# Quantised graph layer followed by two graph attention layers with top-p selection

A Trainium2 kernel in raw Bass, and a series of changes to it. Each change is traced through the code, then its result is given.

Layer 0 normalises and quantises `x`, multiplies it by the quantised weights, and aggregates it with 16 adjacency tiles, each split into an fp16 high and low part in `AT`. Two stages follow: the tensor engine forms logits, the scalar engine fills `E` with exponentials, and the vector engine searches each row for the threshold `THR` that keeps a top-p mass of 0.9 (`first_guess`, `search`, `settle`, `keep`). Kept rows are transposed into `ET` for further products, while SP streams tiles between DRAM and SBUF. Each engine runs its own instruction stream, and named semaphores order them. Within the vector engine, `Chain` counts instructions on `c_dve`: `ct` waits for everything counted so far, apart from the last `behind` instructions, while `ct.free` only adds to the count.

## The inputs

The reference program's inputs, by name, type and shape:

~~~text
x: float32 [2048, 512]
adj: float32 [2048, 2048]
L0_gnn_adj_scaling_factor: float32 []
L0_gnn_weight: float32 [512, 512]
L0_gnn_wgt_alpha: float32 []
L0_gnn_act_alpha: float32 []
L0_gnn_act_alpha2: float32 []
L1_gnn_W1: float32 [512, 64]
L1_gnn_W2: float32 [64, 64]
L1_gnn_W3: float32 [512, 64]
L1_gnn_U1_0: float32 [512, 512]
L1_gnn_U1_1: float32 [512, 512]
L1_gnn_U2_0: float32 [512, 512]
L1_gnn_U2_1: float32 [512, 512]
L1_gnn_gamma: float32 [512]
L1_gnn_beta: float32 [512]
~~~

## The kernel

This version passes the check below. Parts that the changes do not touch are left out, as marked.

~~~python
import numpy as np
import concourse.bass as bass
from concourse import mybir
from contextlib import ExitStack
F32, F16, I32 = mybir.dt.float32, mybir.dt.float16, mybir.dt.int32
ALU, ACT, AX = mybir.AluOpType, mybir.ActivationFunctionType, mybir.AxisListType
P = 128
N, D, DA = 2048, 512, 64
T = N // P
KC = D // P
G = 4
NG = T // G
CH = 512
NC = N // CH
ROUND = 12582912.0
EPS = 1e-5
SX, SW, SA, SV = 2.0 ** 10, 2.0 ** 8, 2.0 ** 10, 2.0 ** 8
SE = 2.0 ** 13
E_TOP = 1.001
TOP_P = 0.9
Z_P, PHI_P = 1.2816, 0.1755
SEARCH = (5, 4)
E_LOW = 2.0 ** -15
BISECT = 42
NEVER = 0
OVERSHOOT = 1.2
NEAR = 0.75
TINY = 1e-30
BELOW = float(np.uint32(0xBFFFFFFF).view(np.float32))
ABOVE = float(np.uint32(0x3FFFFFFF).view(np.float32))
WIN = 8
(U, D_, HI, DHI, UP, DP, LO, DLO, DU, DD, WU, WD, R0, R1, S0, S1, B0, B1, F_, TGT, THR, MEAN, MSQ, VAR, SIG, LNU,
 A1, A2, BAD, DEN, FLIP, RS) = range(32)
OPEN = 1
R_GROUPS = 3
R_BEHIND = 2
R_FIRST = T - R_GROUPS * (G // 2) - R_BEHIND
RUN = 4
R_HI = 2 + 2 * T
R_ALL = R_HI + T
R_CUTS = (0, 4, 18, 25, 29, 43, R_ALL)
class Chain:
    def __init__(self, eng, sem, base=0):
        self.eng, self.sem, self.base, self.n = eng, sem, base, 0
    def __call__(self, ins, behind=0):
        self.n += 1
        ins.then_inc(self.sem, 1)
        self.eng.wait_ge(self.sem, self.base + self.n - behind)
    def free(self, ins):
        self.n += 1
        ins.then_inc(self.sem, 1)
def build(nc, x, adjT, scal, w, W1T, W2, W3, U10, U11, U20, U21, gamma, beta, out):
    ctx = ExitStack()
    with ctx:
        def sb(name, shape, dt):
            return ctx.enter_context(nc.sbuf_tensor(name, shape, dt))
        def bank(name):
            return ctx.enter_context(nc.psum_tensor(name, [P, CH], F32))
        def sem(name):
            return ctx.enter_context(nc.semaphore(name))
        def dram(name, shape, dt):
            return nc.dram_tensor(name, shape, dt, kind="Internal").ap()
# ... lines 63 to 68 left out
        x1_d = dram("x1_d", [T, P, D], F32)
        u21_d = dram("u21_d", [P, KC, 2, D], F16)
        XR = sb("XR", [P, T, 2, D], F16)
        VR = sb("VR", [P, T, 2, D], F16)
        x_all = XR[:, :, :, :].rearrange("p t h d -> p t (h d)").bitcast(F32)
        E = sb("E", [P, 2 * G, N], F32)
        Phh = sb("Phh", [P, N], F16)
        Plz = sb("Plz", [P, N], F16)
        Khl = sb("Khl", [P, 2, N], F16)
        ET = sb("ET", [P, 2, T, P], F16)
        AT = sb("AT", [P, 2, T, P], F16)
        WS = sb("WS", [P, N], F32)
        UW = sb("UW", [P, KC, 2, D], F16)
        WPK = sb("WPK", [P, KC, 2, 2, P], F16)
        gam = sb("gam", [P, D], F32)
        bet = sb("bet", [P, D], F32)
        XF = sb("XF", [P, D], F32)
        XHL = sb("XHL", [P, 2, D], F16)
        XT = sb("XT", [P, 2, KC, P], F16)
        PKf = sb("PKf", [P, 2 * P], F32)
        UO = sb("UO", [P, D], F32)
        RT = sb("RT", [P, D], F32)
        VHL = sb("VHL", [P, 2, D], F16)
        AD = sb("AD", [P, D], F32)
# ... lines 93 to 103 left out
        rinv = sb("rinv", [P, T], F32)
        rden = sb("rden", [P, 2 * G], F32)
        ls = sb("ls", [P, 2 * G, NC], F32)
        lq = sb("lq", [P, 2 * G, 2], F32)
        tot = sb("tot", [P, 2 * G], F32)
        nmx = sb("nmx", [P, 2 * G], F32)
        g4 = sb("g4", [P, 32, G], F32)
        gi2 = sb("gi2", [P, 4, G], I32)
        squares = sb("squares", [P, N // 2], mybir.dt.bfloat16)
        u0 = sb("u0", [P, G], F32)
        w8 = sb("w8", [P, G, WIN], F32)
        pre = sb("pre", [P, 2, G, 8 + 1 + WIN], F32)
        ge = sb("ge", [P, G, 1 + WIN], F32)
        h8 = sb("h8", [P, G, WIN], F32)
        flag = sb("flag", [P, 32], F32)
        fq = sb("fq", [P, 4], F32)
        frs = rstd
        ZT = Khl[:, 0, 0:2 * D].bitcast(F32)
        FIN = [(G * b, G * b + G) for b in range(NG - 1)] + [(T - G, T - 1), (T - 1, T)]
# ... lines 123 to 141 left out
        LB = [bank("LB0"), bank("LB1")]
        TB = [bank("TB0"), bank("TB1")]
        AB, RB, XB, UB = bank("AB"), bank("RB"), bank("XB"), bank("UB")
# ... lines 145 to 171 left out
        def weights_src(u):
            return u.rearrange("(k p) d -> p k d", p=P)
# ... lines 174 to 184 left out
        def r_of(g, p):
            return R_FIRST + g * (G // 2) + min(g, R_BEHIND) + p if g < R_GROUPS else None
        def nothing(s, g):
            pass
        @block.sync
        def _(sp):
# ... lines 191 to 197 left out
            sp.dma_start(w3s, W3.rearrange("(k p) d -> p k d", p=P)).then_inc(s_wsmall, 16)
            sp.dma_start(raw[:, 0, :], adjT[0]).then_inc(s_raw, 16)
            sp.dma_start(gam[:, :], gamma.partition_broadcast(P)).then_inc(s_gb, 16)
            sp.dma_start(bet[:, :], beta.partition_broadcast(P)).then_inc(s_gb, 16)
# ... lines 202 to 208 left out
            def l0_stores(t):
                sp.wait_ge(s_x1, t + 1)
                sp.dma_start(x1_d[t], X1T).then_inc(s_x1out, 16)
            def x_store(n, t):
                sp.wait_ge(s_xl, n + 1 + OPEN)
                sp.dma_start(x_parts[t], XHL[:, :, :]).then_inc(s_xout, 16)
            def post0_stores(t):
                x_store(t, t)
                sp.wait_ge(s_ue, t + 1 + OPEN)
                sp.dma_start(xu10_d[t], UO[:, :]).then_inc(s_uout, 16)
                sp.wait_ge(s_vl, t + 1 + OPEN)
                sp.dma_start(v_parts[t], VHL[:, :, :]).then_inc(s_vout, 16)
            def adj_in(t):
                sp.wait_ge(s_raw, 16 * t)
                sp.wait_ge(s_ah, t - 1)
                sp.wait_ge(s_al, t - 1)
                sp.dma_start(raw[:, t % 2, :], adjT[t]).then_inc(s_raw, 16)
            def at_out(t):
                sp.wait_ge(s_ah, t + 1)
                sp.wait_ge(s_al, t + 1)
                sp.dma_start(adj_parts[t], AT[:, :, :, :].rearrange("p h t c -> p h (t c)")).then_inc(s_atout, 16)
            adj_in(1)
            at_out(0)
            l0_stores(0)
            with sp.Fori(1, T - 1) as t:
                adj_in(t + 1)
                at_out(t)
                post0_stores(t - 1)
                l0_stores(t)
            at_out(T - 1)
            post0_stores(T - 2)
            l0_stores(T - 1)
            post0_stores(T - 1)
            def at_hi_in(s, t):
                sp.wait_ge(s_rh, t + s * T)
                sp.dma_start(AT[:, 0, :, :].rearrange("p t c -> p (t c)"), adj_parts[t, :, 0]).then_inc(s_atinh, 16)
            def at_lo_in(s, t):
                sp.wait_ge(s_r, t + s * T)
                sp.dma_start(AT[:, 1, :, :].rearrange("p t c -> p (t c)"), adj_parts[t, :, 1]).then_inc(s_atinl, 16)
            def ad_in(s, t):
                sp.wait_ge(s_rsum, t + s * T)
                sp.dma_start(AD[:, :], (z0_d if s else xu10_d)[t]).then_inc(s_adin, 16)
            def r_store(s, t):
                if s == 0:
                    sp.wait_ge(s_vl, t + T + 1 + OPEN)
                    sp.dma_start(v_parts[t], VHL[:, :, :]).then_inc(s_vout, 16)
                else:
                    sp.wait_ge(s_rsum, t + T + 1)
                    sp.dma_start(z1_d[t], RT[:, :]).then_inc(s_rout, 16)
            def r_tiles(s):
                at_hi_in(s, 0)
                at_lo_in(s, 0)
                ad_in(s, 0)
                with sp.Fori(1, R_FIRST + 1) as t:
                    at_hi_in(s, t)
                    at_lo_in(s, t)
                    ad_in(s, t)
                    r_store(s, t - 1)
            def z_in(t):
                sp.wait_ge(s_y, t + OPEN)
                sp.wait_ge(s_rout, 16 * t + 16 + OPEN)
                sp.dma_start(ZT, z1_d[t]).then_inc(s_zin, 16)
            def y_store(t):
                sp.wait_ge(s_y, t + 1 + OPEN)
                sp.dma_start(z1_d[t], UO[:, :]).then_inc(s_yout, 16)
            def z0_store(t):
                sp.wait_ge(s_ue, t + T + 1 + OPEN)
                sp.dma_start(z0_d[t], UO[:, :]).then_inc(s_uout, 16)
# ... lines 277 to 288 left out
            def fin_out(b):
                sp.wait_ge(s_res, b + 1)
                k = FIN[b][1] - FIN[b][0]
                y = fin_y[b % 2][:, 0:k, :] if b < len(FIN) - 1 else UO[:, :].unsqueeze(1)
                sp.dma_start(out[slice(*FIN[b])].rearrange("t p d -> p t d"), y).then_inc(s_out, 16)
# ... lines 294 to 325 left out
            def r_behind(s, r):
                at_hi_in(s, r + 1)
                at_lo_in(s, r + 1)
                ad_in(s, r + 1)
                r_store(s, r)
            for s in range(2):
                sp.wait_ge(s_vout, 16 * T * (s + 1) + OPEN)
                sp.wait_ge(s_xout, 16 * T * (s + 1))
                sp.wait_ge(s_uout, 16 * T * (s + 1) + OPEN)
                sp.wait_ge(s_atout, 16 * T)
                sp.wait_ge(s_x1out, 16 * T + OPEN)
                sp.wait_ge(s_u21out, 16)
# ... lines 338 to 353 left out
        def _(pool):
# ... lines 355 to 376 left out
            for n in range(4):
                pool.wait_ge(s_upart_h, n + 1)
                q.tensor_tensor(u_parts[n][:, :, 1, :], u_raw, u_parts[n][:, :, 0, :],
                                ALU.subtract).then_inc(s_upart_l, 1)
            def x_lo(n):
                pool.wait_ge(s_xf, n + 1)
                pool.wait_ge(s_xh, n + 1)
                q.tensor_tensor(XHL[:, 1, :], XF[:, :], XHL[:, 0, :], ALU.subtract).then_inc(s_xl, 1)
            def pk_lo(n, s, t, before, count):
                i = bass.ts(t, P)
                pool.wait_ge(s_pkc, n + 1 + OPEN)
                pool.wait_ge(before, count + OPEN)
                q.tensor_tensor(Plz[0:DA, i], PKf[0:DA, 0:P], Phh[0:DA, i], ALU.subtract).then_inc(s_pklo, 1)
                pool.wait_ge(s_pklo, 2 * n + 1 + OPEN)
                q.tensor_tensor(Khl[DA:P, s, i], PKf[DA:P, P:2 * P], Khl[DA:P, s, i], ALU.subtract).then_inc(s_pklo, 1)
                pool.wait_ge(s_pklo, 2 * n + 2 + OPEN)
            def v_lo(m):
                pool.wait_ge(s_vh, m + 1)
                q.tensor_tensor(VHL[:, 1, :], RT[:, :], VHL[:, 0, :], ALU.subtract).then_inc(s_vl, 1)
            def l0(t):
                pool.wait_ge(s_var, t + 1)
                q.tensor_tensor(sc[:, 14:15], sc[:, 13:14], powc[:, 0, 0:1], ALU.pow).then_inc(s_pow, 1)
# ... lines 399 to 407 left out
            def terms(s, g):
                pool.wait_ge(s_gvar, s * NG + g + 1)
                q.tensor_tensor(g4[:, SIG, :], g4[:, VAR, :], powc[:, 1, 0:G], ALU.pow).then_inc(s_gsig, 1)
            def r_sum(s, t):
                r = t + s * T
                pool.wait_ge(s_adin, 16 * r + 16)
                pool.wait_ge(s_re, r + 1 + OPEN)
                q.tensor_tensor(RT[:, :], RT[:, :], AD[:, :], ALU.add).then_inc(s_rsum, 1)
                if s == 0:
                    v_lo(T + r)
            def r_tiles(s):
                with pool.Fori(0, R_FIRST) as t:
                    r_sum(s, t)
# ... lines 421 to 441 left out
            def pairs(s, g):
                for i in range(G):
                    tile(s, g, i)
# ... lines 445 to 447 left out
        def _(pe):
# ... lines 449 to 451 left out
            pe.wait_ge(s_vmean, 1)
            mm(LB[0][:, 0:2], mean_w[:, :], sc[:, 5:7], start=True, stop=True).then_inc(s_wstat, 1)
            pe.wait_ge(s_wsmall, 48)
            for k in range(KC):
# ... lines 456 to 459 left out
            def xq_transposed(b, i):
                t = b * G + i
                pe.wait_ge(s_xq, b + 1)
                pe.wait_ge(s_xqTc, max(t - 1, 0) + OPEN)
                for k in range(KC):
                    ins = tr(TB[i % 2][:, :].bitcast(F16)[:, k * P:(k + 1) * P], xq[b % 2][:, i, k * P:(k + 1) * P], ident[:, :])
                ins.then_inc(s_xqT, 1)
            def xq_product(b, i):
                t = b * G + i
                pe.wait_ge(s_xqTc, t + 1 + OPEN)
                pe.wait_ge(s_mm1r, max(t - 1, 0) + OPEN)
                for k in range(KC):
                    ins = mm(banks[i % 2][:, :], XT[:, i % 2, k, :], wq[:, k, :], start=(k == 0), stop=(k == KC - 1))
                ins.then_inc(s_mm1, 1)
            for b in range(NG):
                xq_transposed(b, 0)
                for i in range(1, G):
                    xq_transposed(b, i)
                    xq_product(b, i - 1)
                xq_product(b, G - 1)
            def adj_product_hi(t):
                pe.wait_ge(s_ah, t + 1)
                pe.wait_ge(s_x1, t)
                for j in range(T):
                    mm(AB[:, :], AT[:, 0, j, :], sup[:, j, :], start=(j == 0), stop=False)
            def adj_product_lo(t, n=None):
                pe.wait_ge(s_al, t + 1)
                for j in range(T):
                    if j == T // 2 and n is not None:
                        x_rest(n)
                    mm(AB[:, :], AT[:, 1, j, :], sup[:, j, :], start=False, stop=(j == T - 1))
                pe.wait_ge(s_part, t + 1)
                mm(LB[0][:, 0:1], key_sums, powc[:, 1, 0:1], start=True, stop=True).then_inc(s_mm2, 1)
            def three(dst, hi, lo, whi, wlo, first=True, last=True):
                n = 0
                for a, b in ((hi, whi), (lo, whi), (hi, wlo)):
                    for k in range(KC):
                        i = mm(dst, a(k), b(k), start=(first and n == 0), stop=(last and n == 3 * KC - 1))
                        n += 1
                return i
            xh, xl = (lambda k: XT[:, 0, k, :]), (lambda k: XT[:, 1, k, :])
            def turned(bank, src):
                for k in range(KC):
                    i = mm(bank[:, k * P:(k + 1) * P], src(k), ident32[:, :], is_transpose=True,
                           start=(k == 0), stop=(k == KC - 1), skip_group_check=True)
                return i
            def less(bank, hi, unit):
                return mm(bank[:, :], unit[:, :], hi, start=False, stop=True, skip_group_check=True)
            def x_turned(n):
                pe.wait_ge(s_xf, n + 1)
                turned(XB, lambda k: XF[:, k * P:(k + 1) * P]).then_inc(s_xT, 1)
            def x_rest(n):
                pe.wait_ge(s_xTh, n + 1)
                less(XB, XT[:, 0, :, :].rearrange("p k c -> p (k c)"), minus).then_inc(s_xTs, 1)
            def pk_product(n):
                for w in range(2):
                    i = three(XB[:, w * P:(w + 1) * P], lambda k: WPK[:, k, w, 0, :], lambda k: WPK[:, k, w, 1, :], xh, xl)
                i.then_inc(s_pk, 1)
            def post0(n):
                pe.wait_ge(s_xTc, n + 1)
                pe.wait_ge(s_ue, n + OPEN)
                three(UB[:, :], xh, xl, lambda k: U10p[:, k, 0, :], lambda k: U10p[:, k, 1, :]).then_inc(s_u, 1)
                pe.wait_ge(s_ve, n + OPEN)
                three(RB[:, :], xh, xl, lambda k: U11p[:, k, 0, :], lambda k: U11p[:, k, 1, :]).then_inc(s_v, 1)
                pk_product(n)
            pe.wait_ge(s_sup, NG)
            adj_product_hi(0)
            adj_product_lo(0)
            pe.wait_ge(s_upart_h, 3)
            pe.wait_ge(s_upart_l, 3)
            pe.wait_ge(s_wpk, 8)
            with pe.Fori(1, T) as t:
                adj_product_hi(t)
                pe.wait_ge(s_pkc, t - 1 + OPEN)
                x_turned(t - 1)
                adj_product_lo(t, t - 1)
                post0(t - 1)
            pe.wait_ge(s_pkc, T - 1 + OPEN)
            x_turned(T - 1)
            x_rest(T - 1)
            post0(T - 1)
            def logits_chunk(s, gq, t, c):
                m = NC * (t + s * T) + c
                if gq:
# ... lines 544 to 549 left out
                mm(LB[c % 2][:, :], Phh[:, bass.ts(t, P)], keys, start=True, stop=False)
                mm(LB[c % 2][:, :], Plz[:, bass.ts(t, P)], keys, start=False, stop=True).then_inc(s_lf, 1)
            def logits(s, g):
                pe.wait_ge(s_pklo, 2 * T * (s + 1) + OPEN)
                if s + g == 0:
                    pe.wait_ge(s_x1, T)
                with pe.Fori(g * G, g * G + G) as t:
                    for c in range(NC):
                        logits_chunk(s, s * NG + g, t, c)
# ... lines 559 to 579 left out
            def r_tiles(s):
                pe.wait_ge(s_vr, 16 * (s + 1))
                with pe.Fori(0, R_FIRST) as t:
                    r_products(s, t, 0, R_ALL)
            def e_turned(qq, slot, c):
                m = NC * qq + c
                pe.wait_ge(s_kept, qq + 1)
                if m >= 2:
                    pe.wait_ge(s_et, m - 1 + OPEN)
                turned(TB[c % 2], lambda b: E[:, slot, c * CH + b * P:c * CH + (b + 1) * P]).then_inc(s_tf, 1)
            def e_rest(qq, c):
                pe.wait_ge(s_eh, NC * qq + c + 1)
                less(TB[c % 2], ET[:, 0, c * KC:(c + 1) * KC, :].rearrange("p b c -> p (b c)"), minus_e).then_inc(s_ts, 1)
            def terms_product(qq, c):
                tiles = range(c * KC, (c + 1) * KC)
# ... lines 595 to 672 left out
            def pairs(s, g):
                pe.wait_ge(s_xr, 16 * (s + 1))
                if s:
                    pe.wait_ge(s_u21in, 16)
                for i in range(G):
                    tile(s, g, i)
            def r_behind(s, t):
                r_products(s, t, 0, R_ALL)
# ... lines 681 to 683 left out
        def _(act):
            a = nc.scalar.activation
            for n in range(4):
                act.wait_ge(s_uin, 16 * (n + 1))
                a(u_raw, u_raw, ACT.Copy, scale=SW).then_inc(s_uscaled, 1)
                act.wait_ge(s_uscaled, n + 1)
                a(u_parts[n][:, :, 0, :], u_raw, ACT.Copy).then_inc(s_upart_h, 1)
                for i in range(G):
                    t = n * G + i
                    act.wait_ge(s_xqT, t + 1 + OPEN)
                    act.wait_ge(s_mm1, max(t - 1, 0) + OPEN)
                    a(XT[:, i % 2, :, :].rearrange("p k c -> p (k c)"),
                      TB[i % 2][:, :].bitcast(F16)[:, 0:D], ACT.Copy).then_inc(s_xqTc, 1)
            def adj_hi(t):
                act.wait_ge(s_raw, 16 * t + 16)
                act.wait_ge(s_mm2, t)
                act.wait_ge(s_atout, 16 * t)
                a(AT[:, 0, :, :].rearrange("p t c -> p (t c)"), raw[:, t % 2, :], ACT.Copy, scale=SA).then_inc(s_ah, 1)
            def x_hi(n, stored):
                act.wait_ge(s_xf, n + 1)
                act.wait_ge(s_xout, 16 * stored)
                a(XHL[:, 0, :], XF[:, :], ACT.Copy).then_inc(s_xh, 1)
            def xT_hi(n):
                act.wait_ge(s_xT, n + 1 + OPEN)
                a(XT[:, 0, :, :].rearrange("p k c -> p (k c)"), XB[:, :], ACT.Copy).then_inc(s_xTh, 1)
            def xT_lo(n):
                act.wait_ge(s_xTs, n + 1)
                a(XT[:, 1, :, :].rearrange("p k c -> p (k c)"), XB[:, :], ACT.Copy).then_inc(s_xTc, 1)
            def pk(n, s, t):
                act.wait_ge(s_pk, n + 1)
                act.wait_ge(s_pklo, 2 * n + OPEN)
                a(PKf[:, :], XB[:, 0:2 * P], ACT.Copy, scale=SV / (SX * SW)).then_inc(c_act, 1)
                a(Phh[:, bass.ts(t, P)], XB[:, 0:P], ACT.Copy, scale=SV / (SX * SW)).then_inc(c_act, 1)
                a(Khl[:, s, bass.ts(t, P)], XB[:, P:2 * P], ACT.Copy, scale=SV / (SX * SW)).then_inc(s_pkc, 1)
            def v_hi(m, stored):
                act.wait_ge(s_vout, 16 * stored + OPEN)
                a(VHL[:, 0, :], RT[:, :], ACT.Copy).then_inc(s_vh, 1)
            def post0(t):
                act.wait_ge(s_u, t + 1)
                act.wait_ge(s_uout, 16 * t + OPEN)
                a(UO[:, :], UB[:, :], ACT.Copy, scale=SV / (SX * SW)).then_inc(s_ue, 1)
                act.wait_ge(s_v, t + 1)
                act.wait_ge(s_vl, t + OPEN)
                a(RT[:, :], RB[:, :], ACT.Copy, scale=SV / (SX * SW)).then_inc(s_ve, 1)
                act.wait_ge(s_ve, t + 1 + OPEN)
                v_hi(t, t)
                pk(t, 0, t)
            act.wait_ge(s_u21out, 16)
            adj_hi(0)
            act.wait_ge(s_mm2, 1)
            adj_hi(1)
            x_hi(0, 0)
            with act.Fori(1, T - 1) as t:
                xT_hi(t - 1)
                xT_lo(t - 1)
                adj_hi(t + 1)
                post0(t - 1)
                x_hi(t, t)
            xT_hi(T - 2)
            xT_lo(T - 2)
            post0(T - 2)
            x_hi(T - 1, T - 1)
# ... lines 746 to 748 left out
            def logits_out(qq, slot, chunks=range(NC)):
                for c in chunks:
                    act.wait_ge(s_lf, NC * qq + c + 1)
                    a(E[:, slot, c * CH:(c + 1) * CH], LB[c % 2][:, :], ACT.Copy, scale=1.0 / (SV * SV),
                      accum_out=ls[:, bass.ds(slot, 1), c:c + 1].rearrange("p a b -> p (a b)")).then_inc(s_lc, 1)
            def squared(qq, slot):
                act.wait_ge(s_lc, NC * qq + NC + OPEN)
                for h in range(2):
                    act.wait_ge(s_sq, 2 * qq + h + OPEN)
                    a(squares[:, :], E[:, slot, h * N // 2:(h + 1) * N // 2], ACT.Square,
                      accum_out=lq[:, bass.ds(slot, 1), h]).then_inc(s_sq, 1)
# ... lines 760 to 769 left out
            def terms(s, g):
                gq = s * NG + g
                for t in range(G):
# ... lines 773 to 777 left out
                    if t == 0:
                        act.wait_ge(s_lnu, gq + 1)
                        a(u0[:, :], g4[:, LNU, :], ACT.Exp).then_inc(s_u0, 1)
            def r_out(s, t):
                r = t + s * T
# ... lines 783 to 785 left out
                else:
                    act.wait_ge(s_vl, 2 * T + OPEN)
                    act.wait_ge(s_rout, 16 * t + OPEN)
                a(RT[:, :], RB[:, :], ACT.Copy, scale=rinv[:, bass.ds(t, 1)]).then_inc(s_re, 1)
                if s == 0:
                    act.wait_ge(s_rsum, r + 1)
                    v_hi(r + T, r + T)
            def r_tiles(s):
                with act.Fori(0, R_FIRST) as t:
                    r_out(s, t)
            def e_hi(qq, c):
                act.wait_ge(s_tf, NC * qq + c + 1 + OPEN)
                if qq:
                    act.wait_ge(s_a, NC * (qq - 1) + c + 1 + OPEN)
                a(ET[:, 0, c * KC:(c + 1) * KC, :].rearrange("p b c -> p (b c)"), TB[c % 2][:, :],
                  ACT.Copy, scale=SE).then_inc(s_eh, 1)
            def e_lo(qq, c):
                act.wait_ge(s_ts, NC * qq + c + 1)
                a(ET[:, 1, c * KC:(c + 1) * KC, :].rearrange("p b c -> p (b c)"), TB[c % 2][:, :],
                  ACT.Copy, scale=SE).then_inc(s_et, 1)
            def tile(s, g, i):
                t = g * G + i
# ... lines 808 to 844 left out
                act.wait_ge(s_kept, qq + 1)
                a(XF[:, :], AB[:, :], ACT.Copy, scale=rden[:, slot:slot + 1]).then_inc(s_xf, 1)
                if first:
                    e_lo(qq + 1, 1)
# ... lines 849 to 852 left out
                if s == 0:
                    act.wait_ge(s_xf, n + 1)
                    act.wait_ge(s_xout, 16 * n)
                    a(XHL[:, 0, :], XF[:, :], ACT.Copy).then_inc(s_xh, 1)
                xT_hi(n)
                if first:
# ... lines 859 to 871 left out
                else:
                    act.wait_ge(s_uout, 32 * T + OPEN)
                    act.wait_ge(s_yout, 16 * t + OPEN)
                a(UO[:, :], UB[:, :], ACT.Copy, scale=SV / (SX * SW)).then_inc(s_ue, 1)
                if s == 0:
                    pk(n, 1, t)
            def pairs(s, g):
                for i in range(G):
                    tile(s, g, i)
# ... lines 881 to 883 left out
        def _(dve):
# ... lines 885 to 896 left out
            NW = D * D
# ... lines 898 to 909 left out
            ch(v.tensor_scalar(w_raw, w_raw, -1.0, 7.0, ALU.max, ALU.mult))
            ch(v.tensor_scalar(w_raw, w_raw, ROUND, ROUND, ALU.add, ALU.subtract))
            v.tensor_copy(wq, w_raw).then_inc(s_quantw, 1)
            for b in range(NG):
                dve.wait_ge(s_xin[b], 16)
                for i in range(G):
                    (ch if i == G - 1 else ch.free)(v.bn_stats(st6[:, i, :], x_all[:, G * b + i, :]))
                for i in range(G):
                    (ch if i == G - 1 else ch.free)(v.bn_aggr(mv[:, G * b + i, :], st6[:, i, :]))
            v.tensor_scalar(rstd[:, :], mv[:, :, 1], EPS, None, ALU.add).then_inc(s_lnvar, 1)
            ch.free(v.memset(pre[:, :, :, :], 0.0))
            ch(v.memset(flag[:, :], 0.0))
            dve.wait_ge(s_lnpow, 1)
            def quantise_x(b):
                tiles = slice(G * b, G * b + G)
                for i in range(G):
                    t = G * b + i
                    (ch if i == G - 1 else ch.free)(v.tensor_scalar(
                        to_round[:, t, :], x_all[:, t, :], mv[:, t, 0:1], rstd[:, t:t + 1], ALU.subtract, ALU.mult))
                u = to_round[:, tiles, :]
                ch(v.tensor_scalar(u, u, 0.0, sc[:, 20:21], ALU.max, ALU.mult))
                ch(v.tensor_scalar(u, u, 1.0, 15.0, ALU.min, ALU.mult))
                if b >= 2:
                    dve.wait_ge(s_xqT, G * (b - 1) + OPEN)
                else:
                    dve.wait_ge(s_quantw, 1)
                v.tensor_scalar(xq[b % 2], u, ROUND, ROUND, ALU.add, ALU.subtract).then_inc(s_xq, 1)
            def quantise_support(b):
                tiles = slice(G * b, G * b + G)
                dve.wait_ge(s_xq, b + 1)
                for i in range(G):
                    t = G * b + i
                    dve.wait_ge(s_mm1, t + 1 + OPEN)
                    v.tensor_scalar(to_round[:, t, :], (AB, RB)[i % 2][:, :], sc[:, 22:23], sc[:, 23:24], ALU.mult,
                                    ALU.mult).then_inc(s_mm1r, 1)
# ... lines 945 to 947 left out
                ch(v.tensor_scalar(u, u, 1.0, 15.0, ALU.min, ALU.mult))
                v.tensor_scalar(sup[:, tiles, :], u, ROUND, ROUND, ALU.add, ALU.subtract).then_inc(s_sup, 1)
            quantise_x(0)
            for b in range(1, NG):
# ... lines 952 to 957 left out
            for wi in range(2):
                src = AD[:, wi * KC * DA:(wi + 1) * KC * DA].rearrange("p (k c) -> p k c", k=KC)
                for half in range(2):
                    c = slice(half * DA, (half + 1) * DA)
                    v.tensor_copy(WPK[:, :, wi, 0, c], src).then_inc(s_wpk, 1)
                    dve.wait_ge(s_wpk, 4 * wi + 2 * half + 1)
                    v.tensor_tensor(WPK[:, :, wi, 1, c], src, WPK[:, :, wi, 0, c], ALU.subtract).then_inc(s_wpk, 1)
            base = ch.n
            def adj_lo(t):
                dve.wait_ge(s_raw, 16 * t + 16)
                v.tensor_reduce(key_sums, raw[:, t % 2, :].rearrange("p (j c) -> p c j", j=T), AX.X,
                                ALU.add).then_inc(s_part, 1)
                dve.wait_ge(s_ah, t + 1)
                v.scalar_tensor_tensor(AT[:, 1, :, :].rearrange("p t c -> p (t c)"), raw[:, t % 2, :], SA,
                                       AT[:, 0, :, :].rearrange("p t c -> p (t c)"), ALU.mult,
                                       ALU.subtract).then_inc(s_al, 1)
            per0 = 7
            def layer0(t):
                ct = Chain(dve, c_dve, t * per0 + base)
                adj_lo(t)
                dve.wait_ge(s_mm2, t + 1)
                dve.wait_ge(s_x1out, 16 * t + OPEN)
                ct(v.tensor_scalar(sc[:, 25:26], LB[0][:, 0:1], 2.0, 1.0, ALU.mult, ALU.add))
                ct(v.tensor_scalar(sc[:, 25:26], sc[:, 25:26], 1e-12, SA, ALU.max, ALU.mult))
                v.scalar_tensor_tensor(X1T, AB[:, :], sc[:, 24:25], x_all[:, t, :], ALU.mult, ALU.add).then_inc(s_x1, 1)
                dve.wait_ge(s_x1, t + 1)
                ct(v.bn_stats(st6[:, 0, :], X1T))
                ct.free(v.reciprocal(rinv[:, bass.ds(t, 1)], sc[:, 25:26]))
                ct(v.bn_aggr(mv[:, 0, :], st6[:, 0, :]))
                v.tensor_scalar(sc[:, 13:14], mv[:, 0, 1:2], EPS, None, ALU.add).then_inc(s_var, 1)
                dve.wait_ge(s_pow, t + 1)
                dve.wait_ge(s_xl, t + OPEN)
                dve.wait_ge(s_xT, t + OPEN)
                ct(v.tensor_scalar(tmp, X1T, mv[:, 0, 0:1], sc[:, 14:15], ALU.subtract, ALU.mult))
                v.tensor_scalar(XF[:, :], tmp, 0.0, SX, ALU.max, ALU.mult).then_inc(s_xf, 1)
                assert ct.n == per0 - 1
            with dve.Fori(0, T) as t:
# ... lines 995 to 997 left out
            def row(k):
                return g4[:, k, :]
            def pair(k):
                return g4[:, k:k + 2, :]
            junk = [WS[:, :].bitcast(mybir.dt.bfloat16)[:, h * N:(h + 1) * N] for h in range(2)]
            def s_of(e, t, k, op):
                return v.scalar_tensor_tensor(junk[t % 2], e, g4[:, k, t:t + 1], e, op, ALU.mult,
                                              accum_out=g4[:, F_, t:t + 1])
            def both(k):
                return g4[:, k:k + 1, :].broadcast_to([P, 2, G])
# ... lines 1008 to 1044 left out
                def running(bufs, k, size):
                    sh = 1
                    while sh < size:
                        a, b = bufs[k], bufs[1 - k]
                        v.tensor_tensor(b[:, :, sh:], a[:, :, sh:], a[:, :, :size - sh], ALU.add)
                        v.tensor_copy(b[:, :, :sh], a[:, :, :sh])
                        v.drain()
                        k, sh = 1 - k, 2 * sh
                    return k
# ... lines 1054 to 1068 left out
            def slots_of(g):
                first = (g % 2) * G
                return [(first + t, t) for t in range(G)], bass.ds(first, G)
            def first_guess(g, gq, ct):
# ... lines 1073 to 1082 left out
                ct(v.tensor_reduce(row(MSQ), lq[:, sl, :], AX.X, ALU.add))
                ct(v.scalar_tensor_tensor(row(VAR), row(MSQ), 1.0 / N, row(A1), ALU.mult, ALU.subtract))
                v.tensor_scalar(row(VAR), row(VAR), 1e-12, None, ALU.max).then_inc(s_gvar, 1)
                dve.wait_ge(s_gsig, gq + 1)
                dve.wait_ge(s_max, G * gq + G)
                ct(v.tensor_tensor(row(A1), row(MEAN), row(VAR), ALU.add))
                ct(v.scalar_tensor_tensor(row(A1), row(SIG), -Z_P, row(A1), ALU.mult, ALU.add))
                ct(v.tensor_tensor(row(A1), row(A1), nmx[:, sl], ALU.add))
                v.tensor_scalar(row(LNU), row(A1), -0.05, None, ALU.min).then_inc(s_lnu, 1)
            def search(g, gq, ct):
                tiles, sl = slots_of(g)
                ct.free(v.memset(row(LO), 0.0))
                ct.free(v.memset(row(HI), E_TOP))
                dve.wait_ge(s_u0, gq + 1)
                ct(v.tensor_copy(row(U), u0[:, :]))
                for it in range(SEARCH_N):
                    for slot, t in tiles:
                        if it == 0:
                            dve.wait_ge(s_exp, G * gq + t + 1)
                            if t == G - 1:
                                ct(v.tensor_scalar(row(TGT), tot[:, sl], TOP_P, None, ALU.mult))
                                ct.free(v.reciprocal(row(A2), row(TGT)))
                                ct.free(v.tensor_scalar(row(DHI), tot[:, sl], -TOP_P, None, ALU.mult))
                                ct(v.tensor_scalar(row(DLO), tot[:, sl], 1.0 - TOP_P, None, ALU.mult))
                                ct.free(v.tensor_tensor(row(RS), row(A2), row(SIG), ALU.mult))
                        ct(s_of(E[:, slot, :], t, U, ALU.is_ge), behind=(1 if t < G - 1 else 0))
                    ct.free(v.tensor_tensor(gi2[:, 0:2, :], both(F_), both(TGT), ALU.is_lt))
                    ct.free(v.tensor_tensor(gi2[:, 2:4, :], both(F_), both(TGT), ALU.is_ge))
                    ct(v.tensor_tensor(row(D_), row(F_), row(TGT), ALU.subtract))
                    ct.free(v.copy_predicated(pair(HI), gi2[:, 0:2, :], pair(U)))
                    ct(v.copy_predicated(pair(LO), gi2[:, 2:4, :], pair(U)))
                    if it == 0:
                        ct.free(v.tensor_copy(pair(UP), pair(U)))
                        ct(v.scalar_tensor_tensor(row(A1), row(D_), 0.5 * OVERSHOOT * TOP_P / PHI_P, row(RS),
                                                  ALU.mult, ALU.mult))
                        ct.free(v.tensor_scalar(row(A2), row(U), 0.5, 0.5 * E_TOP, ALU.mult, ALU.add))
                        ct(v.tensor_scalar(row(A1), row(A1), 1.0, 0.3, ALU.add, ALU.max))
                        ct(v.tensor_tensor(row(A1), row(A1), row(A1), ALU.mult))
                        ct(v.tensor_tensor(row(A1), row(A1), row(U), ALU.mult))
                        ct(v.tensor_tensor(row(U), row(A1), row(A2), ALU.min))
                    elif it < SEARCH_N - 1:
                        ct(v.tensor_tensor(g4[:, DU:WD + 1, :], g4[:, U:DHI + 1, :], g4[:, UP:DLO + 1, :], ALU.subtract))
                        ct.free(v.tensor_copy(pair(UP), pair(U)))
                        ct(v.tensor_scalar(pair(R0), g4[:, DD:WD + 1:2, :], TINY, None, ALU.add))
                        ct(v.reciprocal(pair(R0), pair(R0)))
                        ct(v.tensor_tensor(pair(R0), pair(R0), g4[:, DU:WU + 1:2, :], ALU.mult))
                        ct(v.tensor_tensor(pair(S0), pair(R0), g4[:, D_:DLO + 1:DLO - D_, :], ALU.mult))
                        ct(v.tensor_tensor(pair(S0), g4[:, U:LO + 1:LO - U, :], pair(S0), ALU.subtract))
                        ct(v.tensor_scalar(row(A1), row(S1), NEAR, None, ALU.mult))
                        ct(v.scalar_tensor_tensor(pair(B0), g4[:, HI:LO + 1:LO - HI, :], 1.0 - NEAR, both(A1),
                                                  ALU.mult, ALU.add))
                        ct(v.tensor_tensor(row(A1), row(S0), row(B1), ALU.max))
                        ct(v.tensor_tensor(row(U), row(A1), row(B0), ALU.min))
            def keep(slot, t):
                v.scalar_tensor_tensor(E[:, slot, :], E[:, slot, :], g4[:, THR, t:t + 1], E[:, slot, :],
                                       ALU.is_ge, ALU.mult, accum_out=g4[:, DEN, t:t + 1])
                v.drain()
                v.reciprocal(row(A1)[:, t:t + 1], g4[:, DEN, t:t + 1])
                v.drain()
                v.tensor_scalar(rden[:, bass.ds(slot, 1)], row(A1)[:, t:t + 1], 1.0 / SE, None,
                                ALU.mult).then_inc(s_kept, 1)
            def settle(g, gq, ct):
                tiles, sl = slots_of(g)
                wide = [P, G, WIN]
                def many(k):
                    return row(k).unsqueeze(2).broadcast_to(wide)
                def bits(u):
                    return u.bitcast(I32)
                ct(v.tensor_tensor(row(A1), row(DLO), row(DHI), ALU.add))
                ct.free(v.tensor_scalar(gi2[:, 0:2, :], both(A1), 0.0, None, ALU.is_lt))
                ct(v.tensor_scalar(row(A2), row(A1), 0.0, 2.0, ALU.is_lt, ALU.mult))
                ct.free(v.copy_predicated(pair(HI), gi2[:, 0:2, :], pair(LO)))
                ct.free(v.tensor_scalar(row(FLIP), row(A2), ABOVE, BELOW, ALU.mult, ALU.add))
                ct(v.tensor_scalar(row(A2), row(A2), -1.0, 1.0, ALU.mult, ALU.add))
                ct(v.tensor_tensor(pre[:, 0, :, 8], row(DHI), row(A2), ALU.mult))
                for slot, t in tiles:
                    ct(v.tensor_scalar(WS[:, :], E[:, slot, :], g4[:, HI, t:t + 1], None, ALU.subtract))
                    ct(v.tensor_scalar(bits(WS[:, :]), bits(WS[:, :]), bits(g4[:, FLIP, t:t + 1]), None,
                                       ALU.bitwise_xor))
                    ct(v.max(w8[:, t, :], WS[:, :]))
                ct(v.tensor_tensor(bits(h8[:, :, :]), bits(w8[:, :, :]), bits(many(FLIP)), ALU.bitwise_xor))
                ct(v.tensor_tensor(pre[:, 0, :, 9:9 + WIN], h8[:, :, :], many(HI), ALU.add))
                for k in range(4):
                    ct(v.tensor_tensor(pre[:, 1 - k % 2, :, 8:], pre[:, k % 2, :, 8:],
                                       pre[:, k % 2, :, 8 - 2 ** k:9 + WIN - 2 ** k], ALU.add))
                ct(v.tensor_scalar(ge[:, :, :], pre[:, 0, :, 8:], 0.0, None, ALU.is_ge))
                ct(v.scalar_tensor_tensor(h8[:, :, :], ge[:, :, 0:WIN], 4.0, w8[:, :, :], ALU.mult, ALU.add))
                ct(v.tensor_reduce(row(A1), h8[:, :, :], AX.X, ALU.min))
                ct.free(v.tensor_tensor(h8[:, :, :], w8[:, :, :], many(A1), ALU.is_equal))
                ct(v.tensor_tensor(bits(row(A2)), bits(row(A1)), bits(row(FLIP)), ALU.bitwise_xor))
                ct.free(v.tensor_tensor(row(THR), row(A2), row(HI), ALU.add))
                ct.free(v.scalar_tensor_tensor(row(A2), row(A2), -1.0, row(A2), ALU.mult, ALU.max))
                ct(v.tensor_reduce(row(BAD), h8[:, :, :], AX.X, ALU.add))
                ct(v.scalar_tensor_tensor(row(A2), row(A2), 2.0, row(HI), ALU.mult, ALU.is_gt))
                ct(v.scalar_tensor_tensor(flag[:, 1:5], ge[:, :, WIN - 1], 0.0, row(A2), ALU.is_equal, ALU.max))
                ct(v.scalar_tensor_tensor(flag[:, 5:9], row(BAD), 1.5, flag[:, 1:5], ALU.is_gt, ALU.max))
                ct(v.tensor_reduce(flag[:, 0:1], flag[:, 5:9], AX.X, ALU.max))
                turned, total = (u[:, :, :].rearrange("p g k -> p (g k)") for u in (h8, w8))
                ct(v.transpose(turned, flag[:, :]))
                ct(v.tensor_reduce(fq[:, 0:1], turned, AX.X, ALU.max))
                for k in range(1, 4):
                    i = v.tensor_copy(fq[0:32, k:k + 1], fq[32 * k:32 * k + 32, 0:1])
                    (ct if k == 3 else ct.free)(i)
                ct(v.tensor_reduce(turned[0:32, 0:1], fq[0:32, :], AX.X, ALU.max))
                v.transpose(total[0:32, :], turned[0:32, :]).then_inc(s_any, 1)
                dve.wait_ge(s_const, 1)
# ... lines 1189 to 1201 left out
            for s in range(2):
                SEARCH_N = SEARCH[s]
# ... lines 1204 to 1213 left out
                def wide(u):
                    return u[:, :].unsqueeze(1).broadcast_to([P, k, D])
# ... lines 1216 to 1237 left out
_INS = ["x", "adjT", "scal", "w", "W1T", "W2", "W3", "U10", "U11", "U20", "U21", "gamma", "beta"]
def kernel(x, adj, L0_gnn_adj_scaling_factor, L0_gnn_weight, L0_gnn_wgt_alpha, L0_gnn_act_alpha, L0_gnn_act_alpha2,
# ... lines 1240 to 1253 left out
    args = [nc.dram_tensor(k, arrays[k].shape, _mybir.dt.float32, kind="ExternalInput").ap() for k in _INS]
    out = nc.dram_tensor("out", (T, P, D), _mybir.dt.float32, kind="ExternalOutput").ap()
# ... lines 1256 to 1259 left out
~~~

## The check

Each version is built for the chip and then run in the instruction-level simulator with its race detector on. The run must end, and the outputs must be finite and agree with the reference within bounds. A version can fail by a data race (a PSUM bank conflict among them), a semaphore race, a deadlock, NaN or inf, wrong values, a read of memory that it has not written, or a refusal by the build. The simulator fills memory that was never written with NaN and refuses most reads of bytes that still belong to an earlier tile.

## Change 1, to the kernel above

This one passes the check and is taken as given; some later changes start from it.

~~~diff
--- before.py
+++ after.py
@@ -23,9 +23,10 @@
 E_LOW = 2.0 ** -15
 BISECT = 42
 NEVER = 0
-OVERSHOOT = 1.2
+OVERSHOOT, CAP = (1.4, 1.2), (2.0, 0.5)
 NEAR = 0.75
 TINY = 1e-30
+SLACK = 2.0 ** -21
 BELOW = float(np.uint32(0xBFFFFFFF).view(np.float32))
 ABOVE = float(np.uint32(0x3FFFFFFF).view(np.float32))
 WIN = 8
@@ -112,7 +113,7 @@
         squares = sb("squares", [P, N // 2], mybir.dt.bfloat16)
         u0 = sb("u0", [P, G], F32)
         w8 = sb("w8", [P, G, WIN], F32)
-        pre = sb("pre", [P, 2, G, 8 + 1 + WIN], F32)
+        pre = sb("pre", [P, 3, G, 8 + 1 + WIN], F32)
         ge = sb("ge", [P, G, 1 + WIN], F32)
         h8 = sb("h8", [P, G, WIN], F32)
         flag = sb("flag", [P, 32], F32)
@@ -918,6 +919,7 @@
                     (ch if i == G - 1 else ch.free)(v.bn_aggr(mv[:, G * b + i, :], st6[:, i, :]))
             v.tensor_scalar(rstd[:, :], mv[:, :, 1], EPS, None, ALU.add).then_inc(s_lnvar, 1)
             ch.free(v.memset(pre[:, :, :, :], 0.0))
+            ch.free(v.memset(ge[:, :, :], 0.0))
             ch(v.memset(flag[:, :], 0.0))
             dve.wait_ge(s_lnpow, 1)
             def quantise_x(b):
@@ -1088,7 +1090,7 @@
                 ct(v.tensor_tensor(row(A1), row(MEAN), row(VAR), ALU.add))
                 ct(v.scalar_tensor_tensor(row(A1), row(SIG), -Z_P, row(A1), ALU.mult, ALU.add))
                 ct(v.tensor_tensor(row(A1), row(A1), nmx[:, sl], ALU.add))
-                v.tensor_scalar(row(LNU), row(A1), -0.05, None, ALU.min).then_inc(s_lnu, 1)
+                v.tensor_scalar(row(LNU), row(A1), -CAP[s], None, ALU.min).then_inc(s_lnu, 1)
             def search(g, gq, ct):
                 tiles, sl = slots_of(g)
                 ct.free(v.memset(row(LO), 0.0))
@@ -1113,13 +1115,14 @@
                     ct(v.copy_predicated(pair(LO), gi2[:, 2:4, :], pair(U)))
                     if it == 0:
                         ct.free(v.tensor_copy(pair(UP), pair(U)))
-                        ct(v.scalar_tensor_tensor(row(A1), row(D_), 0.5 * OVERSHOOT * TOP_P / PHI_P, row(RS),
+                        ct(v.scalar_tensor_tensor(row(A1), row(D_), -OVERSHOOT[s] * TOP_P / PHI_P, row(RS),
                                                   ALU.mult, ALU.mult))
-                        ct.free(v.tensor_scalar(row(A2), row(U), 0.5, 0.5 * E_TOP, ALU.mult, ALU.add))
-                        ct(v.tensor_scalar(row(A1), row(A1), 1.0, 0.3, ALU.add, ALU.max))
-                        ct(v.tensor_tensor(row(A1), row(A1), row(A1), ALU.mult))
-                        ct(v.tensor_tensor(row(A1), row(A1), row(U), ALU.mult))
-                        ct(v.tensor_tensor(row(U), row(A1), row(A2), ALU.min))
+                        ct.free(v.tensor_scalar(row(B0), row(U), 0.5, 0.5 * E_TOP, ALU.mult, ALU.add))
+                        ct(v.tensor_scalar(row(A2), row(A1), 1.0, 1.0, ALU.add, ALU.max))
+                        ct(v.reciprocal(row(A2), row(A2)))
+                        ct(v.scalar_tensor_tensor(row(A1), row(A1), 0.0, row(A2), ALU.min, ALU.subtract))
+                        ct(v.scalar_tensor_tensor(row(A1), row(A1), -1.0, row(U), ALU.mult, ALU.mult))
+                        ct(v.tensor_tensor(row(U), row(A1), row(B0), ALU.min))
                     elif it < SEARCH_N - 1:
                         ct(v.tensor_tensor(g4[:, DU:WD + 1, :], g4[:, U:DHI + 1, :], g4[:, UP:DLO + 1, :], ALU.subtract))
                         ct.free(v.tensor_copy(pair(UP), pair(U)))
@@ -1162,19 +1165,25 @@
                     ct(v.max(w8[:, t, :], WS[:, :]))
                 ct(v.tensor_tensor(bits(h8[:, :, :]), bits(w8[:, :, :]), bits(many(FLIP)), ALU.bitwise_xor))
                 ct(v.tensor_tensor(pre[:, 0, :, 9:9 + WIN], h8[:, :, :], many(HI), ALU.add))
-                for k in range(4):
-                    ct(v.tensor_tensor(pre[:, 1 - k % 2, :, 8:], pre[:, k % 2, :, 8:],
-                                       pre[:, k % 2, :, 8 - 2 ** k:9 + WIN - 2 ** k], ALU.add))
-                ct(v.tensor_scalar(ge[:, :, :], pre[:, 0, :, 8:], 0.0, None, ALU.is_ge))
+                for k, (a, b) in enumerate(((0, 1), (1, 2), (2, 1), (1, 2))):
+                    ct(v.tensor_tensor(pre[:, b, :, 8:], pre[:, a, :, 8:],
+                                       pre[:, a, :, 8 - 2 ** k:9 + WIN - 2 ** k], ALU.add))
+                ct(v.tensor_scalar(ge[:, :, 1:], pre[:, 2, :, 9:], 0.0, None, ALU.is_ge))
                 ct(v.scalar_tensor_tensor(h8[:, :, :], ge[:, :, 0:WIN], 4.0, w8[:, :, :], ALU.mult, ALU.add))
                 ct(v.tensor_reduce(row(A1), h8[:, :, :], AX.X, ALU.min))
-                ct.free(v.tensor_tensor(h8[:, :, :], w8[:, :, :], many(A1), ALU.is_equal))
                 ct(v.tensor_tensor(bits(row(A2)), bits(row(A1)), bits(row(FLIP)), ALU.bitwise_xor))
                 ct.free(v.tensor_tensor(row(THR), row(A2), row(HI), ALU.add))
-                ct.free(v.scalar_tensor_tensor(row(A2), row(A2), -1.0, row(A2), ALU.mult, ALU.max))
+                ct(v.scalar_tensor_tensor(row(A1), row(A2), -1.0, row(A2), ALU.mult, ALU.max))
+                ct.free(v.tensor_tensor(h8[:, :, :], pre[:, 0, :, 9:], many(THR), ALU.subtract))
+                ct.free(v.tensor_tensor(row(A2), row(HI), row(THR), ALU.max))
+                ct(v.scalar_tensor_tensor(row(A1), row(A1), 2.0, row(HI), ALU.mult, ALU.is_gt))
+                ct.free(v.scalar_tensor_tensor(h8[:, :, :], h8[:, :, :], -1.0, h8[:, :, :], ALU.mult, ALU.max))
+                ct(v.scalar_tensor_tensor(row(A2), row(A1), SLACK, row(A2), ALU.mult, ALU.mult))
+                ct.free(v.scalar_tensor_tensor(row(THR), row(A2), -0.5, row(THR), ALU.mult, ALU.add))
+                ct(v.tensor_tensor(h8[:, :, :], h8[:, :, :], many(A2), ALU.is_le))
                 ct(v.tensor_reduce(row(BAD), h8[:, :, :], AX.X, ALU.add))
-                ct(v.scalar_tensor_tensor(row(A2), row(A2), 2.0, row(HI), ALU.mult, ALU.is_gt))
-                ct(v.scalar_tensor_tensor(flag[:, 1:5], ge[:, :, WIN - 1], 0.0, row(A2), ALU.is_equal, ALU.max))
+                ct(v.scalar_tensor_tensor(row(A1), row(BAD), 1.5, row(A1), ALU.is_gt, ALU.mult))
+                ct(v.scalar_tensor_tensor(flag[:, 1:5], ge[:, :, WIN - 1], 0.0, row(A1), ALU.is_equal, ALU.max))
                 ct(v.scalar_tensor_tensor(flag[:, 5:9], row(BAD), 1.5, flag[:, 1:5], ALU.is_gt, ALU.max))
                 ct(v.tensor_reduce(flag[:, 0:1], flag[:, 5:9], AX.X, ALU.max))
                 turned, total = (u[:, :, :].rearrange("p g k -> p (g k)") for u in (h8, w8))
~~~

## Change 2, on top of change 1

~~~diff
--- before.py
+++ after.py
@@ -919,7 +919,6 @@
                     (ch if i == G - 1 else ch.free)(v.bn_aggr(mv[:, G * b + i, :], st6[:, i, :]))
             v.tensor_scalar(rstd[:, :], mv[:, :, 1], EPS, None, ALU.add).then_inc(s_lnvar, 1)
             ch.free(v.memset(pre[:, :, :, :], 0.0))
-            ch.free(v.memset(ge[:, :, :], 0.0))
             ch(v.memset(flag[:, :], 0.0))
             dve.wait_ge(s_lnpow, 1)
             def quantise_x(b):
@@ -1154,10 +1153,9 @@
                 ct(v.tensor_tensor(row(A1), row(DLO), row(DHI), ALU.add))
                 ct.free(v.tensor_scalar(gi2[:, 0:2, :], both(A1), 0.0, None, ALU.is_lt))
                 ct(v.tensor_scalar(row(A2), row(A1), 0.0, 2.0, ALU.is_lt, ALU.mult))
-                ct.free(v.copy_predicated(pair(HI), gi2[:, 0:2, :], pair(LO)))
                 ct.free(v.tensor_scalar(row(FLIP), row(A2), ABOVE, BELOW, ALU.mult, ALU.add))
-                ct(v.tensor_scalar(row(A2), row(A2), -1.0, 1.0, ALU.mult, ALU.add))
-                ct(v.tensor_tensor(pre[:, 0, :, 8], row(DHI), row(A2), ALU.mult))
+                ct(v.copy_predicated(pair(HI), gi2[:, 0:2, :], pair(LO)))
+                ct(v.scalar_tensor_tensor(pre[:, 0, :, 8], row(DHI), -1.0, row(DHI), ALU.mult, ALU.min))
                 for slot, t in tiles:
                     ct(v.tensor_scalar(WS[:, :], E[:, slot, :], g4[:, HI, t:t + 1], None, ALU.subtract))
                     ct(v.tensor_scalar(bits(WS[:, :]), bits(WS[:, :]), bits(g4[:, FLIP, t:t + 1]), None,
~~~

The change removes the memset of `ge`, and in `settle` it moves the `copy_predicated` into `HI` and replaces the sign multiply for `pre[:, 0, :, 8]` by a minimum of `DHI` and its negative. Two things are to be checked: whether column 0 of `ge` is written before `settle` reads `ge[:, :, 0:WIN]`, and whether the minimum yields the same value from the `DHI` left by the copy.

`ge` is [P, G, 1 + WIN], nine columns per tile. The removed `ch.free(v.memset(ge[:, :, :], 0.0))` covered all nine. `settle` itself writes `ge[:, :, 1:]`, columns 1 to 8, from `pre[:, 2, :, 9:]`. The next instruction adds `ge[:, :, 0:WIN]`, columns 0 to 7, times 4.0 to `w8`. In the first `settle`, columns 1 to 7 are freshly written and waited for, but column 0 has had its only covering write taken away. The read therefore takes in unwritten bytes; no wait can mend that, because a write is missing and not an order. Unless those bytes happen to be zero, they shift the first candidate of the following minimum, so the fault is not one of the simulator alone.

`DHI` starts at -0.9 times the total and later takes `D_` only where `F_` is below `TGT`, so it is negative; `DLO` is never negative. Unflipped, the minimum of `DHI` and `-DHI` is `DHI`. Flipped, the waited `copy_predicated` has put `DLO` there and the minimum is `-DLO`. This place holds; the read of `ge` breaks the version.

Verdict: it reads memory that it has not written, or goes out of bounds.

Result: the version read memory that it had not written, or went out of bounds.

~~~text
RuntimeError: Attempt to read data for sbuf tensor ge (id: 50) accessed memory that's partially uninitialized
~~~

## Change 3, on top of change 1

~~~diff
--- before.py
+++ after.py
@@ -731,7 +731,7 @@
                 pk(t, 0, t)
             act.wait_ge(s_u21out, 16)
             adj_hi(0)
-            act.wait_ge(s_mm2, 1)
+            act.wait_ge(s_mm1, T + OPEN)
             adj_hi(1)
             x_hi(0, 0)
             with act.Fori(1, T - 1) as t:
@@ -1154,10 +1154,9 @@
                 ct(v.tensor_tensor(row(A1), row(DLO), row(DHI), ALU.add))
                 ct.free(v.tensor_scalar(gi2[:, 0:2, :], both(A1), 0.0, None, ALU.is_lt))
                 ct(v.tensor_scalar(row(A2), row(A1), 0.0, 2.0, ALU.is_lt, ALU.mult))
-                ct.free(v.copy_predicated(pair(HI), gi2[:, 0:2, :], pair(LO)))
                 ct.free(v.tensor_scalar(row(FLIP), row(A2), ABOVE, BELOW, ALU.mult, ALU.add))
-                ct(v.tensor_scalar(row(A2), row(A2), -1.0, 1.0, ALU.mult, ALU.add))
-                ct(v.tensor_tensor(pre[:, 0, :, 8], row(DHI), row(A2), ALU.mult))
+                ct(v.copy_predicated(pair(HI), gi2[:, 0:2, :], pair(LO)))
+                ct(v.scalar_tensor_tensor(pre[:, 0, :, 8], row(DHI), -1.0, row(DHI), ALU.mult, ALU.min))
                 for slot, t in tiles:
                     ct(v.tensor_scalar(WS[:, :], E[:, slot, :], g4[:, HI, t:t + 1], None, ALU.subtract))
                     ct(v.tensor_scalar(bits(WS[:, :]), bits(WS[:, :]), bits(g4[:, FLIP, t:t + 1]), None,
~~~

The change makes the scalar engine wait on `s_mm1` instead of `s_mm2` ahead of `adj_hi(1)`, and in `settle` it forms `pre[:, 0, :, 8]` as a minimum after a waited `copy_predicated`. Two things are to be checked: whether `adj_hi(1)` still writes `AT` only after tile 0's products and store, and whether the minimum equals the former signed `DHI` in both flip cases.

`adj_hi(1)` itself still contains `act.wait_ge(s_mm2, t)` and `act.wait_ge(s_atout, 16 * t)`, that is 1 and 16. `s_mm2` reaches 1 on the matmul after the 32 products of tile 0 that read both parts of `AT`; `adj_product_lo(0)` had waited for `s_al` 1, so the vector engine's read of `AT[:, 0]` is over too. `s_atout` 16 is the full completion of tile 0's store. So `AT` is free. The new target, `T + OPEN` = 17, is 16 `xq_product` increments plus the opening count. All 16 stand before that `s_mm2` matmul on the tensor engine, and the Trainium skill's page "TensorE: Matmul & The Clock Gate" states that matmuls complete in program order. The new wait thus asks for nothing that `adj_hi(1)` did not already need.

`DHI` is negative, since it starts at -0.9 times the total and takes `D_` only where `F_` is below `TGT`; `DLO` is at least 0. Formerly the factor was 1 or, when flipped, -1 on a `DHI` overwritten by `DLO`. The minimum gives `DHI` and `-DLO`, the same values, and the `ct` on `copy_predicated` finishes `DHI` first.

Verdict: it passes the check.

Result: the version passed the check.

## Change 4, to the kernel above

~~~diff
--- before.py
+++ after.py
@@ -1151,10 +1151,9 @@
                 ct(v.tensor_tensor(row(A1), row(DLO), row(DHI), ALU.add))
                 ct.free(v.tensor_scalar(gi2[:, 0:2, :], both(A1), 0.0, None, ALU.is_lt))
                 ct(v.tensor_scalar(row(A2), row(A1), 0.0, 2.0, ALU.is_lt, ALU.mult))
-                ct.free(v.copy_predicated(pair(HI), gi2[:, 0:2, :], pair(LO)))
                 ct.free(v.tensor_scalar(row(FLIP), row(A2), ABOVE, BELOW, ALU.mult, ALU.add))
-                ct(v.tensor_scalar(row(A2), row(A2), -1.0, 1.0, ALU.mult, ALU.add))
-                ct(v.tensor_tensor(pre[:, 0, :, 8], row(DHI), row(A2), ALU.mult))
+                ct(v.copy_predicated(pair(HI), gi2[:, 0:2, :], pair(LO)))
+                ct(v.scalar_tensor_tensor(pre[:, 0, :, 8], row(DHI), -1.0, row(DHI), ALU.mult, ALU.min))
                 for slot, t in tiles:
                     ct(v.tensor_scalar(WS[:, :], E[:, slot, :], g4[:, HI, t:t + 1], None, ALU.subtract))
                     ct(v.tensor_scalar(bits(WS[:, :]), bits(WS[:, :]), bits(g4[:, FLIP, t:t + 1]), None,
~~~

The change reorders the start of `settle` so that `FLIP` is computed before a waited `copy_predicated` into `HI`, and computes `pre[:, 0, :, 8]` as the minimum of `DHI` and its negative. Two things are to be checked: whether that minimum equals the former product of `DHI` and the sign in both flip cases, and whether `HI`, `DHI` and `FLIP` are complete before their readers start.

`search` lets `HI` and `DHI` take `U` and `D_` only where `F_` is below `TGT`, and `DHI` starts at -0.9 times the total, so `DHI` is negative. `LO` and `DLO` take them where `F_` is at least `TGT`, `DLO` from a start of 0.1 times the total, so `DLO` is never negative. Formerly `A2` became 1, or -1 where `DLO + DHI` was below 0, and multiplied `DHI` after the copy. Unflipped, that gave `DHI`, and the minimum of `DHI` and `-DHI` is `DHI`. Flipped, `DHI` holds `DLO`, the product was `-DLO`, and so is the minimum. A factor of 1 or -1 rounds nothing, so the values agree.

Counting from the start of `settle`, `A1` is 1, the free `gi2` 2, and `A2` 3 with a wait for 3. The free `FLIP` is 4 and `copy_predicated` 5, with a wait for 5. Only then does instruction 6 read `DHI`, and after its own wait the loop over `tiles` reads `HI` and `FLIP`. The sign formerly left in `A2` is not missed, since `A2` is rewritten by the later `ALU.bitwise_xor` before it is read.

Verdict: it passes the check.

Result: the version passed the check.
